# A change to a kernel

A Trainium2 kernel in raw Bass. Each change is traced through the code before it is run; then its result is given, and at the end why.

## The inputs

From the reference program:

~~~python
kernel_name = 'mk_cond_resid_d2_seqx_r2_08221c'
_drawn_inputs = setup_inputs
def setup_inputs(seed: int=0):
    np.random.seed(seed)
    _w = jnp.asarray
    def _rec_inputs():
        import jax
        import jax.numpy as jnp
        _rk = jax.random.key(seed)
        x = -0.0003929 + 0.9999 * jax.random.normal(jax.random.fold_in(_rk, 1), (4, 1024, 1024), jnp.float32)
        _lenS = 1024 - jax.random.randint(jax.random.fold_in(_rk, 7), (4,), 0, max(1, 1024 // 4) + 1, jnp.int32)
        _lenS2 = 1024 - jax.random.randint(jax.random.fold_in(_rk, 8), (4,), 0, max(1, 1024 // 4) + 1, jnp.int32)
        cond_2048 = 0.00782532 + 1.00527 * jax.random.normal(jax.random.fold_in(_rk, 11), (4, 1024), jnp.float32)
        return (x, cond_2048)
    x, cond_2048 = _rec_inputs()
    def _L0_cond_setup():
        import jax, jax.numpy as jnp
        import numpy as np
        HEADS = 16
        EPS = 1e-06
        def _rms_norm(x, g):
            xf = x.astype(jnp.float32)
            y = xf * jax.lax.rsqrt(jnp.mean(xf * xf, axis=-1, keepdims=True) + EPS)
            return y.astype(x.dtype) * g
        key = jax.random.key(seed)
        ks = jax.random.split(key, 6)
        b, n, dim, emb_dim = (4, 1024, 1024, 1024)
        d_head = dim // HEADS
        return {'x': jax.random.normal(ks[0], (b, n, dim), jnp.float32), 'emb': jax.random.normal(ks[1], (b, 1, emb_dim), jnp.float32), 'W_emb': jax.random.normal(ks[2], (emb_dim, 2 * dim), jnp.float32) * emb_dim ** (-0.5), 'b_emb': jnp.zeros((2 * dim,), jnp.float32), 'g_norm': jnp.ones((dim,), jnp.float32), 'W_qkv': jax.random.normal(ks[3], (dim, 3 * dim), jnp.float32) * dim ** (-0.5), 'g_q': jnp.ones((d_head,), jnp.float32), 'g_k': jnp.ones((d_head,), jnp.float32), 'W_out': jax.random.normal(ks[4], (dim, dim), jnp.float32) * dim ** (-0.5)}
    _L0_cond_all = _L0_cond_setup()
    _L0_cond_in = {k: v for k, v in _L0_cond_all.items() if k in ('W_emb', 'b_emb', 'g_norm', 'W_qkv', 'g_q', 'g_k', 'W_out')}
    del _L0_cond_all
    def _L1_cond_setup():
        import jax, jax.numpy as jnp
        import numpy as np
        key = jax.random.key(seed)
        k1, k2, k3 = jax.random.split(key, 3)
        B, L, D, K = (4, 2048, 1024, 4)
        x = jax.random.normal(k1, (B, L, D), dtype=jnp.float32)
        w = jax.random.normal(k2, (K, 1, D), dtype=jnp.float32) * 0.1
        b = jax.random.normal(k3, (D,), dtype=jnp.float32) * 0.1
        return {'x': x, 'w': w, 'b': b}
    _L1_cond_all = _L1_cond_setup()
    _L1_cond_in = {k: v for k, v in _L1_cond_all.items() if k in ('b',)}
    del _L1_cond_all
    return {'x': x, 'cond_2048': cond_2048, 'L0_cond_W_emb': _L0_cond_in['W_emb'], 'L0_cond_b_emb': _L0_cond_in['b_emb'], 'L0_cond_g_norm': _L0_cond_in['g_norm'], 'L0_cond_W_qkv': _L0_cond_in['W_qkv'], 'L0_cond_g_q': _L0_cond_in['g_q'], 'L0_cond_g_k': _L0_cond_in['g_k'], 'L0_cond_W_out': _L0_cond_in['W_out'], 'L1_cond_b': _L1_cond_in['b']}
def setup_inputs(seed=0):
    import zlib
    import numpy as np
    out = dict(_drawn_inputs(seed))
    spreads = {'L0_cond_b_emb': (0.0, 0.1),
     'L0_cond_g_norm': (1.0, 0.578),
     'L0_cond_g_q': (1.0, 0.6),
     'L0_cond_g_k': (1.0, 0.6)}
    factors = {}
    for name, (base, spread) in spreads.items():
        noise = np.random.default_rng([zlib.crc32(name.encode()), seed]).standard_normal(out[name].shape)
        drawn = base * np.exp(spread * noise) if base else spread * noise
        out[name] = jnp.asarray(drawn.astype(out[name].dtype))
    for name, factor in factors.items():
        out[name] = (out[name] * factor).astype(out[name].dtype)
    return out
~~~

## The kernel

This version passes the check below. Parts that the changes do not touch are left out, as marked.

~~~python
from contextlib import ExitStack
import numpy as np
import concourse.bass as bass
from concourse import mybir
P = 128
F32 = mybir.dt.float32
F16 = mybir.dt.float16
U32 = mybir.dt.uint32
I32 = mybir.dt.int32
ALU = mybir.AluOpType
ACT = mybir.ActivationFunctionType
AX = mybir.AxisListType
RMAX = bass.bass_isa.ReduceOp.max
EPS = 1e-6
DH = 64
# ... lines 16 to 18 left out
QKV_DOWN = 2.0 ** -16
QK_UP = 64.0
P_SHIFT = 12 * float(np.log(2.0))
EXPONENT = 0x7F800000
TINY = 1e-30
def need(eng, sem, count):
    if isinstance(count, int) and count <= 0:
        return
    eng.wait_ge(sem, count)
def dims(x, W_qkv):
    B, N, D = x.shape
# ... lines 30 to 32 left out
def bass_cond_attention_conv(nc, x, cond, W_emb, b_emb, g_norm, W_qkv, g_q, g_k, W_out, b_conv, out):
    B, N, D, K = dims(x, W_qkv)
    U = B * K
    with ExitStack() as ctx:
        def sb(name, shape, dt):
            return ctx.enter_context(nc.sbuf_tensor(name, shape, dt))
        const = dict(
            eye32=sb("eye32", [P, P], F32), eye16=sb("eye16", [P, P], F16),
# ... lines 41 to 47 stand in the diff
            l_scale=sb("l_scale", [P, 1], F32),
            taps=sb("taps", [P, B, K], F32), conv_b=sb("conv_b", [P, K], F32),
            power=sb("power", [P, 4 * K], F32),
        )
        w_dram = nc.dram_tensor("w_dram", [K, P, K, 2, 6 * DH], F16, kind="Internal").ap()
        xn_dram = nc.dram_tensor("xn_dram", [U - K, P, K * 2 * P], F16, kind="Internal").ap()
        o_dram = nc.dram_tensor("o_dram", [B * (K // 2) * K, P, 4 * P], F16, kind="Internal").ap()
# ... lines 55 to 57 left out
def prepare(nc, const, w_dram, mod_dram, x, cond, W_emb, b_emb, g_norm, W_qkv, g_q, g_k, W_out, b_conv):
    B, N, D, K = dims(x, W_qkv)
# ... lines 60 to 62 left out
    with ExitStack() as ctx:
        def sb(name, shape, dt):
            return ctx.enter_context(nc.sbuf_tensor(name, shape, dt))
        def psum(name, shape, dt):
            return ctx.enter_context(nc.psum_tensor(name, shape, dt))
        def sem(name):
            return ctx.enter_context(nc.semaphore(name))
# ... lines 70 to 136 left out
        def _(sp):
# ... lines 138 to 141 left out
            sp.dma_start(gq[:, 0, :], g_q.rearrange("(a d) -> a d", a=1).to_broadcast([P, DH])).then_inc(g_in, 16)
            sp.dma_start(gq[:, 1, :], g_k.rearrange("(a d) -> a d", a=1).to_broadcast([P, DH])).then_inc(g_in, 16)
# ... lines 144 to 160 left out
        def _(pool):
            nc.gpsimd.memset(const["eye32"][:], 0.0).then_inc(eye, 1)
# ... lines 163 to 169 left out
            nc.gpsimd.tensor_copy(const["eye16"][:], const["eye32"][:]).then_inc(eyed, 1)
# ... lines 171 to 175 left out
        def _(act):
            act.wait_ge(wo_scaled, 1)
            for c in range(K):
                nc.scalar.activation(const["wo"][:, c, 0, :], wo_raw[:, c, :], ACT.Copy,
                                     scale=wo_top[:, 3:4]).then_inc(wo_hi, 1)
            for c in range(K):
# ... lines 182 to 184 left out
                for j in range(3):
                    nc.scalar.activation(by_head(c, 0, j), raw_by_head(c, j), ACT.Copy,
                                         scale=wq_inv[:, c:c + 1]).then_inc(wq_hi, 1)
            act.wait_ge(emb_mm, K)
            nc.scalar.activation(ss_row[:], ps_row[:], ACT.Copy).then_inc(emb_row, 1)
        @block.tensor
        def _(pe):
            pe.wait_ge(small_in, 64)
            pe.wait_ge(eyed, 1)
            nc.tensor.transpose(ps_s[:, 0:rows], small[:], const["eye32"][0:rows, 0:rows]).then_inc(small_t, 1)
            pe.wait_ge(small_c, 1)
            cT = smallT[:, 0:B * K].rearrange("p (b c) -> p c b", c=K)
            for c in range(K):
                pe.wait_ge(emb_in[c % 2], 16 * (c // 2 + 1))
                for n in range(NE):
                    last = nc.tensor.matmul(ps_row[:, n * 512:(n + 1) * 512], cT[:, c, :],
                                            emb_w[:, c % 2, n * 512:(n + 1) * 512], start=(c == 0), stop=(c == K - 1))
                last.then_inc(emb_mm, 1)
            pe.wait_ge(emb_row, 1)
            for m in range(2 * K):
                last = nc.tensor.transpose(ps_t[:, m * B:(m + 1) * B], ss_row[:, m * P:(m + 1) * P],
                                           const["eye32"][0:B, 0:B])
            last.then_inc(emb_t, 1)
            pe.wait_ge(mod_done, 1)
            nc.tensor.transpose(ps_s[0:B * 2 * K, 0:P], wide[:].rearrange("p b i k -> p (b i k)"),
                                const["eye32"][:]).then_inc(mod_t, 1)
        @block.vector
        def _(v):
            steps = [0]
            def step(ins):
                steps[0] += 1
                ins.then_inc(dve, 1)
                v.wait_ge(dve, steps[0])
            def power_of_two(out, in_):
                step(nc.vector.tensor_scalar(in_, in_, TINY, None, ALU.max))
                step(nc.vector.tensor_scalar(out.bitcast(U32), in_.bitcast(U32), EXPONENT, None, ALU.bitwise_and))
# ... lines 221 to 223 left out
            step(nc.vector.tensor_tensor(const["g_qk"][:], gq[:, 0, :], gq[:, 1, :], ALU.mult))
            step(nc.vector.tensor_reduce(gmax[:, 0:1], const["g_qk"][:], axis=AX.X, op=ALU.max,
                                         apply_absolute_value=True))
            power_of_two(gmax[:, 1:2], gmax[:, 0:1])
            step(nc.vector.reciprocal(gmax[:, 2:3], gmax[:, 1:2]))
# ... lines 229 to 238 stand in the diff
                                             const["eye32"][:], ALU.add))
                step(nc.vector.tensor_reduce(wo_max[:, c:c + 1], wo_raw[:, c, :], axis=AX.X, op=ALU.max,
# ... lines 241 to 244 left out
            step(nc.vector.reciprocal(wo_top[:, 3:4], wo_top[:, 2:3]))
            nc.vector.tensor_scalar(wo_top[:, 3:4], wo_top[:, 3:4], W_UP, None, ALU.mult).then_inc(wo_scaled, 1)
# ... lines 247 to 251 left out
            for c in range(K):
# ... lines 253 to 257 left out
                nc.vector.tensor_scalar(wq_inv[:, c:c + 1], wq_inv[:, c:c + 1], W_UP, None,
                                        ALU.mult).then_inc(wq_scaled, 1)
                v.wait_ge(wq_scaled, c + 1)
                for j in range(3):
                    v.wait_ge(wq_hi, 3 * c + j + 1)
                    for h in range(2):
                        last = nc.vector.scalar_tensor_tensor(
# ... lines 265 to 267 left out
                last.then_inc(wq_lo, 1)
# ... lines 269 to 307 left out
            step(nc.vector.reciprocal(const["back"][:], const["y_scale"][:]))
            step(nc.vector.tensor_copy(const["taps"][:], smallT[:, 0:B * K].rearrange("p (b c) -> p b c", c=K)))
            step(nc.vector.tensor_scalar(const["taps"][:, B - 1, :], const["taps"][:, B - 1, :], 1.0, None, ALU.add))
            step(nc.vector.tensor_copy(const["conv_b"][:], smallT[:, row_cb:rows]))
def main(nc, const, w_dram, mod_dram, xn_dram, o_dram, x, W_qkv, out):
    B, N, D, K = dims(x, W_qkv)
    U = B * K
    NS = 2 * K
    HN = N // 2
    KH = K // 2
    NG = K // 2
# ... lines 319 to 325 stand in the diff
        def sb(name, shape, dt):
            return ctx.enter_context(nc.sbuf_tensor(name, shape, dt))
        def psum(name, shape, dt):
            return ctx.enter_context(nc.psum_tensor(name, shape, dt))
        def sem(name):
            return ctx.enter_context(nc.semaphore(name))
        w_sb = sb("w_sb", [P, K, 2, 6 * DH], F16)
        xn_sb = sb("xn_sb", [P, K, 2 * K, P], F16)
        stage = sb("stage", [P, 2, 2 * KH, 3 * DH], F32)
        x_in = sb("x_in", [P, D], F32)
        qk_pair = sb("qk_pair", [P, 2, 2, KH, 2 * DH], F16)
        stack = sb("stack", [P, 2, 4, N], F16)
        v_pair = sb("v_pair", [P, 2, 2 * K, 2 * DH], F16)
# ... lines 339 to 349 stand in the diff
        eye_x = sb("eye_x", [P, P], F32)
        one = sb("one", [P, 1], F32)
        y_now = sb("y_now", [P, 2], F32)
        yT = sb("yT", [P, 4, H + QG], F32)
        ends = sb("ends", [P, K, H], F32)
        acc = sb("acc", [P, 4, QG], F32)
        pair = sb("pair", [P, 2, D], F16)
        pairT = sb("pairT", [P, 2 * K, P], F16)
        rows = sb("rows", [P, 2, D], F32)
        neg = sb("neg", [P, NS], F32)
        bias = sb("bias", [P, NS], F32)
        total = sb("total", [P, 2 * NS], F32)
        ms = sb("ms", [P, 4 * KH], F32)
# ... lines 363 to 369 stand in the diff
        w_in = [sem(f"w_in{i}") for i in range(4)]
        xn_in = [sem(f"xn_in{i}") for i in range(K)]
# ... lines 372 to 398 left out
        max_done = sem("max_done")
        bias_done = sem("bias_done")
        exp_done = sem("exp_done")
        hi_done = sem("hi_done")
        lo_done = sem("lo_done")
# ... lines 404 to 416 stand in the diff
        oT_ld = sem("oT_ld")
        last_oT_ld = [sem(f"last_oT_ld{i}") for i in range(NG)]
# ... lines 419 to 439 left out
        def in_units(unit, eng, load_rows=None):
            for u in range(U):
                if load_rows and u % K == 0 and u // K + 1 < B:
                    load_rows(u // K + 1)
                unit(u, u % 2, qkv=u + 1 < U, xs=u + K < U, outs=u >= K, fins=u > K)
        last_oT = [xn_sb[:, 2 * i:2 * i + 2].rearrange("p a c n -> p (a c n)").rearrange(
            "p (c s n) -> p c s n", c=K, s=2) for i in range(NG)]
        last_xr = [w_sb[:].rearrange("p c s n -> p (c s n)").bitcast(F32)[:, i * D:(i + 1) * D].rearrange(
            "p (a n) -> p a n", a=2) for i in range(3)]
# ... lines 449 to 455 stand in the diff
            return NS * u + s
        def static(u):
            return isinstance(u, int)
        @block.sync
        def _(sp):
            def passed():
                sp.sem_inc(gate, 1)
            def load_rows(b):
                need(sp, x_mod, K * b)
                sp.dma_start(rows[:].rearrange("p i n -> p (i n)"),
                             mod_dram[b].rearrange("(a i) k p -> a (i k p)", a=1).to_broadcast([P, 2 * D])
# ... lines 467 to 502 left out
            def transpose_p(u, s):
                sp.wait_ge(lo_done, slot(u, s) + 1)
# ... lines 505 to 509 left out
            def store_o(u, g):
                sp.wait_ge(o_low, NG * u + g + 1)
                passed()
                sp.dma_start(o_dram[bass.ds((u // K) * (NG * K) + g * K + u % K, 1)].rearrange("a p n -> (a p) n"),
                             oT_pair[:].rearrange("p s n -> p (s n)")).then_inc(o_st, 16)
            def load_oT(T):
                need(sp, op_mm, 2 * T)
                passed()
                sp.wait_ge(o_st, 16 * (NG * (T + K - 1) + 2))
# ... lines 519 to 533 left out
            def unit(u, par, qkv, xs, outs, fins):
# ... lines 535 to 538 left out
                begun = not (static(u) and u == 0)
# ... lines 540 to 600 left out
            def load_last_oT(g):
                sp.wait_ge(o_st, 16 * (NG * (U - 1) + g + 1))
# ... lines 603 to 631 left out
        def _(pe):
            def score(u, p, par):
# ... lines 634 to 639 left out
                for i, j in ((0, 2), (0, 3), (1, 2)):
                    for n in range(2):
                        for h in range(2):
                            rows_ = slice(DH * h, DH * h + DH)
                            last = nc.tensor.matmul(scores[:, h, n * HN:(n + 1) * HN],
# ... lines 645 to 647 left out
                            if i == 1 and n == 1:
                                last.then_inc(qk_done, 1)
# ... lines 650 to 656 stand in the diff
                        pe.wait_ge(pT_in[4 * (g % 2) + i], 16 * (2 * u + g // 2 + 1))
                for c in range(part * KH, (part + 1) * KH):
                    for i, j in ((0, 0), (1, 0), (0, 1)):
# ... lines 660 to 681 stand in the diff
                    if t == 0:
                        need(pe, h_ev, 3 * w)
# ... lines 684 to 687 left out
                for c in range(2 * q0, 2 * q1):
                    if t == 0 and c % 2 == 0:
                        pe.wait_ge(w_in[c // 2], 16 * (w + 1))
                    for i, j in ((0, 0), (0, 1), (1, 0)):
                        last = nc.tensor.matmul(proj[:, t % 2, 0:6 * DH], xn_sb[:, t, i * K + c, :], w_sb[:, c, j, :],
                                                start=(c == 0 and i == j == 0), stop=(c == K - 1 and i == 1))
                if q1 == 4:
                    last.then_inc(qkv_mm, 1)
            def stacks(w, hf, j, bank, free):
# ... lines 697 to 700 left out
                for a in range(2):
                    for t in range(KH):
                        last = nc.tensor.transpose(f16_bank[:, a, t * P:(t + 1) * P], qk_pair[:, j, a, t, :],
                                                   const["eye16"][:])
                last.then_inc(h_tr, 1)
            def out_product(T, par, hh, i, oT_, xr_, free):
# ... lines 707 to 715 left out
                for a in range(2):
                    last = nc.tensor.matmul(dst[:, a * P:(a + 1) * P], xr_[:, a, (2 * hh + i) * P:(2 * hh + i + 1) * P],
                                            eye_x[:], start=False, stop=(a == 1))
                if i == 1:
                    last.then_inc(op_mm, 1)
            def out_transposes(T, hh, free):
                pe.wait_ge(cv, 16 * T + 8 * (hh + 1))
                need(pe, *free)
                for a in range(2):
                    for i in range(2):
                        last = nc.tensor.transpose(misc[:, (2 * a + i) * P:(2 * a + i + 1) * P],
                                                   acc[:, 2 * hh + i, a * P:(a + 1) * P], const["eye32"][:])
                last.then_inc(f_tr, 1)
            def unit(u, par, qkv, xs, outs, fins):
                w, T = u + 1, u - K
                begun = not (static(u) and u == 0)
                for p in range(K):
                    score(u, p, par)
                    if p % 2 == 0 and p >= 4:
# ... lines 735 to 744 stand in the diff
                    if qkv:
                        for t, q0, q1 in quarters[p]:
                            project(w, t, q0, q1, T - 1 if fins else None)
                    if outs and p >= 5:
                        free0 = ((oT_ld, 8 * (T - par) + 16), (xr_ld, 16 * (T + 1)), (eye_done, T - par + 2),
                                 (qkv_ev, K * w + 7) if qkv else (y_ev, 2 * T - 1))
                        free1 = ((h_ev, 3 * w + 2) if qkv else (y_ev, 2 * T),)
# ... lines 752 to 765 left out
                    elif p == 1 and begun:
                        attend(u - 1, 3, 1 - par, 0)
                    if qkv and not outs and p == 5:
# ... lines 769 to 773 left out
            stacks(0, 0, 1, proj[:, 1, :], (qkv_ev, K))
            stacks(0, 1, 1, misc[:], (h_ev, 1))
# ... lines 776 to 782 stand in the diff
                T = U - K + i
# ... lines 784 to 791 left out
        @block.scalar
# ... lines 793 to 810 stand in the diff
                if t % KH == 0:
                    need(act, h_lo, 2 * (w - 1) + hf + 1)
                    need(act, v_lo, 2 * (w - 1) + hf + 1)
                nc.scalar.activation(stage[:, hf, 2 * (t % KH):2 * (t % KH) + 2, :],
                                     proj[:, t % 2, 0:6 * DH].rearrange("p (h n) -> p h n", h=2), ACT.Copy,
                                     scale=QKV_DOWN).then_inc(qkv_ev, 1)
            def squares(w, hf, free):
# ... lines 818 to 820 left out
                nc.scalar.activation(square[:].rearrange("p (t n) -> p t n", n=2 * DH),
                                     stage[:, hf, :, 0:2 * DH], ACT.Square).then_inc(h_sq, 1)
            def high_halves(w, hf):
                act.wait_ge(h_n, 2 * (2 * w + hf) + 2)
                need(act, h_tr, 4 * w + 2 * hf)
                for j in range(2):
                    last = nc.scalar.activation(
                        qk_pair[:, j, 0].rearrange("p t (h d) -> p (t h) d", d=DH),
                        stage[:, hf, :, j * DH:(j + 1) * DH], ACT.Copy)
                last.then_inc(h_hi, 1)
            def high_values(w, par, hf):
                act.wait_ge(qkv_ev, K * w + (hf + 1) * KH)
                need(act, pv_done, NG * (w - 1))
                nc.scalar.activation(v_pair[:, par, 2 * KH * hf:2 * KH * (hf + 1), 0:DH],
                                     stage[:, hf, :, 2 * DH:3 * DH], ACT.Copy).then_inc(v_hi, 1)
            def read_stacks(w, par, hf, j, count, bank, done=h_ev):
                act.wait_ge(h_tr, 4 * w + count + 1)
                nc.scalar.activation(stack[:, par, 2 * j:2 * j + 2, hf * HN:(hf + 1) * HN],
                                     bank.bitcast(F16).rearrange("p (a n) -> p a n", a=2),
                                     ACT.Copy).then_inc(done, 1)
# ... lines 841 to 846 left out
            def x_high(v, buffer, pair_, free):
# ... lines 848 to 869 stand in the diff
                nc.scalar.activation(eye_x[:], const["eye32"][:], ACT.Copy,
                                     scale=y_now[:, 1:2]).then_inc(eye_done, 2)
            def read_y(T, scales, hh):
# ... lines 873 to 875 left out
                nc.scalar.activation(yT[:, 2 * hh:2 * hh + 2, H:H + QG],
                                     proj[:, hh, :].rearrange("p (m n) -> p m n", m=2), ACT.Copy,
                                     scale=y_now[:, 0:1]).then_inc(y_ev, 1)
            def read_out(T, hh):
                act.wait_ge(f_tr, 2 * T + hh + 1)
                nc.scalar.activation(fin(hh), misc[:], ACT.Copy).then_inc(f_ev, 1)
            def unit(u, par, qkv, xs, outs, fins):
# ... lines 883 to 892 stand in the diff
                        if xs:
                            x_square(v, par, 2, x_in[:], (x_ld, 16 * (u + 1)), pair[:, 1], (xT_in, 16 * u))
                    if p == 1 and qkv:
                        read_projection(w, 1)
                    if p == 2 and qkv:
                        read_projection(w, 2)
                    if p == 3 and qkv:
                        read_projection(w, 4)
                    if p == 5:
                        if qkv:
# ... lines 903 to 906 left out
                    if p == 6:
                        if outs:
                            read_y(T, T - par + 2, 0)
                        if qkv:
                            read_stacks(w, 1 - par, 0, 0, 0, misc[:])
                            read_stacks(w, 1 - par, 0, 1, 1, proj[:, 1, :])
                        if qkv and outs:
                            high_halves(w, 1)
                    if qkv and outs and p == 7:
                        read_stacks(w, 1 - par, 1, 1, 2, misc[:], k_ev)
# ... lines 917 to 933 stand in the diff
                        read_projection(w, 0)
                    if p == 1 and xs:
                        x_high(v, x_in[:], pair, (xT_in, 16 * u))
                    if p == 2:
                        if fins:
                            read_out(T - 1, 0)
                        if qkv:
                            read_projection(w, 3)
                            squares(w, 0, (x_lo, v + 1) if xs else (h_ss, 2 * w))
                    if p == 3 and qkv:
# ... lines 944 to 974 left out
            read_stacks(0, 0, 1, 0, 3, proj[:, 0, :])
# ... lines 976 to 986 stand in the diff
                for hh in range(2):
# ... lines 988 to 992 left out
        def _(pool):
            def half_power(w, hf):
                pool.wait_ge(h_ms, 2 * w + hf + 1)
                need(pool, h_n, 2 * (2 * w + hf))
                nc.gpsimd.tensor_tensor(rs[:], ms[:], const["power"][:, 0:4 * KH], ALU.pow).then_inc(h_pw, 1)
            def half_low(w, hf):
                pool.wait_ge(h_hi, 2 * w + hf + 1)
                for j in range(2):
                    last = nc.gpsimd.tensor_tensor(
# ... lines 1002 to 1004 left out
                last.then_inc(h_lo, 1)
            def low_values(w, par, hf):
                pool.wait_ge(v_hi, 2 * w + hf + 1)
                vp = v_pair[:, par, 2 * KH * hf:2 * KH * (hf + 1), :]
                nc.gpsimd.tensor_tensor(vp[:, :, DH:2 * DH], stage[:, hf, :, 2 * DH:3 * DH], vp[:, :, 0:DH],
                                        ALU.subtract).then_inc(v_lo, 1)
# ... lines 1011 to 1014 left out
                                        ALU.pow).then_inc(x_pw, 1)
# ... lines 1016 to 1049 stand in the diff
                if v < K:
                    x_power(v, v % 4, 4)
            for hf in range(2):
                half_power(0, hf)
# ... lines 1054 to 1077 stand in the diff
                                      misc[:].bitcast(F16).rearrange("p (a n) -> p a n", a=2)).then_inc(k_ev, 1)
            def sums(w, hf):
                n = 2 * w + hf
                dve.wait_ge(h_sq, n + 1)
                nc.vector.tensor_reduce(ms[:], square[:].rearrange("p (t d) -> p t d", d=DH), axis=AX.X,
                                        op=ALU.add).then_inc(h_ss, 1)
                dve.wait_ge(h_ss, n + 1)
                nc.vector.tensor_scalar(ms[:], ms[:], 1.0 / (DH * QK_UP ** 2), const["eps_u"][:, bass.ds(w, 1)],
                                        ALU.mult, ALU.add).then_inc(h_ms, 1)
            def normalise(w, hf):
# ... lines 1088 to 1091 left out
                nc.vector.tensor_tensor(qk_, qk_, r_, ALU.mult).then_inc(h_n, 1)
# ... lines 1093 to 1095 left out
                nc.vector.tensor_tensor(q_, q_, g_, ALU.mult).then_inc(h_n, 1)
            def x_mean(v, i, ring):
                dve.wait_ge(x_sq, v + 1)
                need(dve, x_pw, v - ring + 1)
                nc.vector.tensor_scalar(msx[:, i, 1:2], msx[:, i, 0:1], 1.0 / D, EPS, ALU.mult,
                                        ALU.add).then_inc(x_ms, 1)
            def x_multiply(v, i, buffer):
                dve.wait_ge(x_pw, v + 1)
                dve.wait_ge(rows_in, 16 * (v // K) + 16)
                nc.vector.scalar_tensor_tensor(out=buffer, in0=buffer, scalar=msx[:, i, 2:3], in1=rows[:, 0],
                                               op0=ALU.mult, op1=ALU.mult).then_inc(x_mul, 1)
# ... lines 1107 to 1131 stand in the diff
                for i, name in enumerate(("y_scale", "back")):
                    nc.vector.tensor_scalar(y_now[:, i:i + 1], one[:], const[name][:, bass.ds(T, 1)], None,
                                            ALU.mult).then_inc(y_set, 1)
            def convolve(T, par, hh, i):
# ... lines 1136 to 1141 left out
                nc.vector.tensor_scalar(yT[:, m, 0:H], ends[:, c, :], const["carry"][:, bass.ds(T, 1)], None,
                                        ALU.mult).then_inc(halo, 1)
                for k in range(TAPS - 1, -1, -1):
                    if k == TAPS - 1:
                        nc.vector.tensor_scalar(acc[:, m, :], yT[:, m, k:k + QG], const["taps"][:, k, c:c + 1],
                                                const["conv_b"][:, c:c + 1], ALU.mult, ALU.add).then_inc(cv, 1)
                        dve.wait_ge(halo, 2 * n + 1)
                        nc.vector.tensor_copy(ends[:, c, :], yT[:, m, QG:QG + H]).then_inc(halo, 1)
                        dve.wait_ge(halo, 2 * n + 2)
                    else:
                        dve.wait_ge(cv, 4 * n + TAPS - 1 - k)
                        nc.vector.scalar_tensor_tensor(out=acc[:, m, :], in0=yT[:, m, k:k + QG],
                                                       scalar=const["taps"][:, k, c:c + 1], in1=acc[:, m, :],
                                                       op0=ALU.mult, op1=ALU.add).then_inc(cv, 1)
            def unit(u, par, qkv, xs, outs, fins):
                w, v, T = u + 1, u + K, u - K
                begun = not (static(u) and u == 0)
# ... lines 1159 to 1176 stand in the diff
                        if fins:
                            convolve(T - 1, 1 - par, 1, 0)
                    if p == 3 and fins:
                        convolve(T - 1, 1 - par, 1, 1)
                    if p == 4 and qkv:
                        normalise(w, 0)
                    if p == 5 and qkv:
                        sums(w, 1)
                    if p == 6 and qkv and not outs:
                        normalise(w, 1)
                    if p == 7 and outs:
# ... lines 1188 to 1197 stand in the diff
                        x_multiply(v, par, x_in[:])
                    if p == 3 and qkv:
                        sums(w, 0)
                    if p == 5 and qkv and outs:
# ... lines 1202 to 1206 left out
            for v in range(K):
                x_mean(v, v % 4, 4)
                x_multiply(v, v % 4, first_x[v])
                x_shift(v, first_x[v])
            for hf in range(2):
# ... lines 1212 to 1224 stand in the diff
                        convolve(T, T % 2, hh, i)
_INS = ["x", "cond_2048", "L0_cond_W_emb", "L0_cond_b_emb", "L0_cond_g_norm", "L0_cond_W_qkv",
# ... lines 1227 to 1242 left out
~~~

## The check

Each version is built for the chip and then run in the instruction-level simulator with its race detector on. The run must end, and the outputs must be finite and agree with the reference within bounds. A version can fail by a data race, a semaphore race, a deadlock, NaN or inf, wrong values, a read of memory that it has not written, or a refusal by the build. The simulator fills memory that was never written with NaN and refuses most reads of bytes that still belong to an earlier tile.

## Change 1, to the kernel above

~~~diff
--- before.py
+++ after.py
@@ -41,7 +41,6 @@
             wo=sb("wo", [P, K, 2, D], F16),
             eps_u=sb("eps_u", [P, U], F32),
             back=sb("back", [P, U], F32),
-            sel=sb("sel", [4, 2 * DH], F16),
             y_scale=sb("y_scale", [P, U], F32),
             carry=sb("carry", [P, U], F32),
             g_qk=sb("g_qk", [P, DH], F32),
@@ -229,10 +228,6 @@
             step(nc.vector.tensor_scalar(const["g_qk"][:], const["g_qk"][:], gmax[:, 2:3], None, ALU.mult))
             step(nc.vector.tensor_scalar(const["l_scale"][:], gmax[:, 1:2], DH ** -0.5 / QK_UP ** 2, None, ALU.mult))
             v.wait_ge(eyed, 1)
-            step(nc.vector.tensor_tensor(
-                const["sel"][:].rearrange("p (h d) -> p h d", d=DH),
-                const["eye32"][0:4, 0:2].rearrange("p (h a) -> p h a", a=1).to_broadcast([4, 2, DH]),
-                const["eye32"][0:4, 2:4].rearrange("p (h a) -> p h a", a=1).to_broadcast([4, 2, DH]), ALU.add))
             for c in range(K):
                 v.wait_ge(wo_in[c % 2], 16 * (c // 2 + 1))
                 step(nc.vector.tensor_tensor(wo_raw[:, c, c * P:(c + 1) * P], wo_raw[:, c, c * P:(c + 1) * P],
@@ -319,7 +314,7 @@
     QG = 2 * P
     TAPS = B
     H = TAPS - 1
-    INV_UP = 2.0 ** 22
+    PROB_UP = 2.0 ** 15
     x_t = x.rearrange("b n d -> (b n) d")
     out_t = out.rearrange("b n d -> (b n) d")
     with ExitStack() as ctx:
@@ -339,11 +334,7 @@
         prob = sb("prob", [P, 2, N], F32)
         p_pair = sb("p_pair", [P, 4, 2, N], F16)
         pT = sb("pT", [P, 8, 2 * K, P], F16)
-        inv = sb("inv", [P, 2, 4], F32)
-        inv_pair = sb("inv_pair", [P, 2, 2, 4], F16)
-        inv_row = sb("inv_row", [4, QG], F16)
-        inv_all = sb("inv_all", [P, QG], F32)
-        oT = sb("oT", [P, QG], F32)
+        inv = sb("inv", [P, 2, 2], F32)
         oT_pair = sb("oT_pair", [P, 2, QG], F16)
         oT_in = sb("oT_in", [P, K, 2, QG], F16)
         xr = sb("xr", [P, 2, HN], F32)
@@ -363,7 +354,7 @@
         rs = sb("rs", [P, 4 * KH], F32)
         msx = sb("msx", [P, 4, 3], F32)
         scores = psum("scores", [P, 2, N], F32)
-        values = psum("values", [P, 512], F32)
+        values = psum("values", [P, 2, QG], F32)
         proj = psum("proj", [P, 2, 512], F32)
         misc = psum("misc", [P, 512], F32)
         gate = sem("gate")
@@ -404,13 +395,7 @@
         pT_in = [sem(f"pT_in{i}") for i in range(8)]
         pv_done = sem("pv_done")
         inv_rc = sem("inv_rc")
-        inv_hi = sem("inv_hi")
         inv_done = sem("inv_done")
-        inv_tr = sem("inv_tr")
-        inv_ev = sem("inv_ev")
-        all_mm = sem("all_mm")
-        all_ev = sem("all_ev")
-        o_done = sem("o_done")
         o_hi = sem("o_hi")
         o_low = sem("o_low")
         o_st = sem("o_st")
@@ -449,7 +434,6 @@
         first_x = [pT[:, i].rearrange("p c n -> p (c n)").bitcast(F32) for i in range(K)]
         first_pair = [p_pair[:, i] for i in range(4)]
         square = x_in
-        inv_bank = values[0:4, QG:QG + P].bitcast(F16)
         def fin(hh):
             return acc[:, 2 * hh:2 * hh + 2, :].rearrange("p m n -> p (m n)")
         def slot(u, s):
@@ -650,7 +634,7 @@
             def attend(u, g, par, part):
                 n = NG * u + g
                 if part == 0:
-                    pe.wait_ge(inv_ev, n + 1)
+                    need(pe, o_low, n - 1)
                     if g == 0:
                         pe.wait_ge(v_lo, 2 * u + 2)
                     for i in range(4):
@@ -660,22 +644,12 @@
                         for h in range(2):
                             first = 4 * (g % 2) + h
                             last = nc.tensor.matmul(
-                                values[DH * h:DH * h + DH, 0:QG].rearrange("p (a n) -> p a n", a=2),
+                                values[DH * h:DH * h + DH, g % 2, :].rearrange("p (a n) -> p a n", a=2),
                                 v_pair[:, par, 2 * c + h, DH * i:DH * i + DH],
                                 pT[:, first:first + 3:2, j * K + c, :],
                                 start=(c == 0 and i == j == 0), stop=(c == K - 1 and j == 1))
                 if part == 1:
                     last.then_inc(pv_done, 1)
-                    nc.tensor.matmul(values[:, QG:2 * QG], const["sel"][:], inv_row[:],
-                                     start=True, stop=True).then_inc(all_mm, 1)
-            def inverses(u, g):
-                n = NG * u + g
-                pe.wait_ge(inv_done, n + 1)
-                need(pe, o_done, n)
-                for a in range(2):
-                    last = nc.tensor.transpose(inv_bank[:, a * P:(a + 1) * P], inv_pair[:, g % 2, a, :],
-                                               const["eye16"][:])
-                last.then_inc(inv_tr, 1)
             def project(w, t, q0, q1, fins=None):
                 if q0 == 0:
                     need(pe, qkv_ev, K * w + t - 1)
@@ -735,10 +709,6 @@
                         attend(u, (p - 4) // 2, par, 1)
                     elif p % 2 == 0 and begun:
                         attend(u - 1, 2 + p // 2, 1 - par, 1)
-                    if p % 2 == 1 and p >= 3:
-                        inverses(u, (p - 3) // 2)
-                    elif p == 1 and begun:
-                        inverses(u - 1, 3)
                     if qkv and p == 7:
                         stacks(w, 1, 1, misc[:], (h_ev, 3 * w + 1))
                         stacks(w, 1, 0, proj[:, 0, :], (y_ev, 2 * T + 1) if outs else (qkv_ev, K * w + 7))
@@ -776,7 +746,6 @@
             stacks(0, 1, 0, proj[:, 0, :], (qkv_ev, K - 1))
             in_units(unit, pe)
             attend(U - 1, 2, 1, 1)
-            inverses(U - 1, 3)
             attend(U - 1, 3, 1, 0)
             attend(U - 1, 3, 1, 1)
             for i in range(K):
@@ -793,18 +762,22 @@
         def _(act):
             def exponent(u, p, h, par):
                 s = 2 * p + h
+                act.wait_ge(max_done, slot(u, s) + 1)
+                nc.scalar.activation(bias[:, s:s + 1], neg[:, s:s + 1], ACT.Copy,
+                                     scale=const["l_scale"][:, 0:1]).then_inc(bias_done, 1)
+                need(act, lo_done, slot(u, s) - 1)
                 act.wait_ge(bias_done, slot(u, s) + 1)
-                need(act, lo_done, slot(u, s) - 1)
-                if s % 4 == 0:
-                    need(act, inv_done, NG * u + s // 4 - 7)
+                if h == 0:
+                    need(act, inv_done, slot(u, s) - 2 * NS + 2)
                 nc.scalar.activation(prob[:, h, :], scores[:, h, :], ACT.Exp, bias=bias[:, s:s + 1],
                                      scale=const["l_scale"][:, 0:1],
                                      accum_out=total[:, par * NS + s:par * NS + s + 1]).then_inc(exp_done, 1)
             def high(u, p, h):
                 s = 2 * p + h
-                act.wait_ge(exp_done, slot(u, s) + 1)
+                act.wait_ge(inv_done, slot(u, s) + 1)
                 need(act, pT_in[(s + 4) % 8], 16 * (2 * u + (s + 4) // 8))
-                nc.scalar.activation(p_pair[:, s % 4, 0, :], prob[:, h, :], ACT.Copy).then_inc(hi_done, 1)
+                nc.scalar.activation(p_pair[:, s % 4, 0, :], prob[:, h, :], ACT.Copy,
+                                     scale=inv[:, p % 2, h:h + 1]).then_inc(hi_done, 1)
             def read_projection(w, t):
                 hf = t // KH
                 act.wait_ge(qkv_mm, K * w + t + 1)
@@ -848,22 +821,12 @@
                 act.wait_ge(x_mod, v + 1)
                 need(act, *free)
                 nc.scalar.activation(pair_[:, 0], buffer, ACT.Copy).then_inc(x_hi, 1)
-            def inverse_rows(u, g):
-                n = NG * u + g
-                act.wait_ge(inv_tr, n + 1)
-                need(act, all_mm, n)
-                nc.scalar.activation(inv_row[:], inv_bank, ACT.Copy).then_inc(inv_ev, 1)
-            def read_inverses(u, g):
-                n = NG * u + g
-                act.wait_ge(all_mm, n + 1)
-                need(act, o_done, n)
-                nc.scalar.activation(inv_all[:], values[:, QG:2 * QG], ACT.Copy,
-                                     scale=1.0 / INV_UP).then_inc(all_ev, 1)
             def o_high(u, g):
                 n = NG * u + g
-                act.wait_ge(o_done, n + 1)
+                act.wait_ge(pv_done, n + 1)
                 need(act, o_st, 16 * n)
-                nc.scalar.activation(oT_pair[:, 0], oT[:], ACT.Copy).then_inc(o_hi, 1)
+                nc.scalar.activation(oT_pair[:, 0], values[:, g % 2, :], ACT.Copy,
+                                     scale=1.0 / PROB_UP).then_inc(o_hi, 1)
             def scaled_eye(T):
                 act.wait_ge(y_set, T + 2)
                 need(act, op_mm, 2 * T)
@@ -883,10 +846,6 @@
                 w, v, T = u + 1, u + K, u - K
                 begun = not (static(u) and u == 0)
                 for p in range(K):
-                    if p % 2 == 1 and p >= 3:
-                        inverse_rows(u, (p - 3) // 2)
-                    elif p == 1 and begun:
-                        inverse_rows(u - 1, 3)
                     if p == 0:
                         if fins:
                             read_y(T - 1, T + par, 1)
@@ -917,17 +876,13 @@
                     exponent(u, p, 0, par)
                     exponent(u, p, 1, par)
                     if p % 2 == 0 and p >= 4:
-                        read_inverses(u, (p - 4) // 2)
+                        o_high(u, (p - 4) // 2)
                     elif p % 2 == 0 and begun:
-                        read_inverses(u - 1, 2 + p // 2)
+                        o_high(u - 1, 2 + p // 2)
                     high(u, p, 0)
                     high(u, p, 1)
                     if qkv and not outs and p == 6:
                         high_halves(w, 1)
-                    if p % 2 == 0 and p >= 4:
-                        o_high(u, (p - 4) // 2)
-                    elif p % 2 == 0 and begun:
-                        o_high(u - 1, 2 + p // 2)
                     if qkv and p == 7:
                         read_stacks(w, 1 - par, 1, 0, 3, proj[:, 0, :])
                     if p == 0 and qkv:
@@ -976,11 +931,8 @@
             high_values(0, 0, 1)
             in_units(unit, act)
             read_y(U - K - 1, U - K, 1)
-            read_inverses(U - 1, 2)
             o_high(U - 1, 2)
-            inverse_rows(U - 1, 3)
             scaled_eye(U - K)
-            read_inverses(U - 1, 3)
             o_high(U - 1, 3)
             for i in range(K):
                 T = U - K + i
@@ -1016,34 +968,23 @@
             def x_low(v, buffer, pair_):
                 pool.wait_ge(x_hi, v + 1)
                 nc.gpsimd.tensor_tensor(pair_[:, 1], buffer, pair_[:, 0], ALU.subtract).then_inc(x_lo, 1)
-            def o_lower(u, g):
-                pool.wait_ge(o_hi, NG * u + g + 1)
-                nc.gpsimd.tensor_tensor(oT_pair[:, 1], oT[:], oT_pair[:, 0], ALU.subtract).then_inc(o_low, 1)
             def unit(u, par, qkv, xs, outs, fins):
                 w, v = u + 1, u + K
                 begun = not (static(u) and u == 0)
                 for p in range(K):
                     if p == 0 and xs:
                         x_power(v, par, 2)
-                    if p == 1 and begun:
-                        o_lower(u - 1, 2)
                     if p == 2 and xs:
                         x_low(v, x_in[:], pair)
-                    if p == 3 and begun:
-                        o_lower(u - 1, 3)
                     if p == 4 and qkv:
                         half_power(w, 0)
                         half_low(w, 0)
                         low_values(w, 1 - par, 0)
-                    if p == 5:
-                        o_lower(u, 0)
-                        if qkv:
-                            half_power(w, 1)
+                    if p == 5 and qkv:
+                        half_power(w, 1)
                     if p == 6 and qkv:
                         half_low(w, 1)
                         low_values(w, 1 - par, 1)
-                    if p == 7:
-                        o_lower(u, 1)
             for v in range(K + 2):
                 if v >= 2:
                     x_low(v - 2, first_x[v - 2], first_pair[(v - 2) % 4])
@@ -1054,24 +995,21 @@
                 half_low(0, hf)
                 low_values(0, 0, hf)
             in_units(unit, pool)
-            for g in range(2, 4):
-                o_lower(U - 1, g)
         @block.vector
         def _(dve):
             def maximum(u, p, h):
                 s = 2 * p + h
                 n = slot(u, s)
                 dve.wait_ge(qk_done, n + 1)
+                need(dve, bias_done, n - NS + 1)
                 nc.vector.tensor_reduce(neg[:, s:s + 1], scores[:, h, :], axis=AX.X, op=ALU.max,
                                         negate=True).then_inc(max_done, 1)
-                dve.wait_ge(max_done, n + 1)
-                nc.vector.tensor_scalar(bias[:, s:s + 1], neg[:, s:s + 1], const["l_scale"][:, 0:1], P_SHIFT,
-                                        ALU.mult, ALU.add).then_inc(bias_done, 1)
             def low(u, p, h):
                 s = 2 * p + h
                 dve.wait_ge(hi_done, slot(u, s) + 1)
-                nc.vector.tensor_tensor(p_pair[:, s % 4, 1, :], prob[:, h, :], p_pair[:, s % 4, 0, :],
-                                        ALU.subtract).then_inc(lo_done, 1)
+                nc.vector.scalar_tensor_tensor(out=p_pair[:, s % 4, 1, :], in0=prob[:, h, :],
+                                               scalar=inv[:, p % 2, h:h + 1], in1=p_pair[:, s % 4, 0, :],
+                                               op0=ALU.mult, op1=ALU.subtract).then_inc(lo_done, 1)
             def read_keys(w, par):
                 dve.wait_ge(h_tr, 4 * w + 3)
                 nc.vector.tensor_copy(stack[:, par, 2:4, HN:2 * HN],
@@ -1107,25 +1045,19 @@
             def x_shift(v, buffer):
                 dve.wait_ge(x_mul, v + 1)
                 nc.vector.tensor_tensor(buffer, buffer, rows[:, 1], ALU.add).then_inc(x_mod, 1)
-            def invert(u, g, par):
-                n = NG * u + g
-                dve.wait_ge(exp_done, slot(u, 4 * g) + 4)
-                need(dve, inv_tr, n - 1)
-                col = par * NS + 4 * g
-                nc.vector.reciprocal(inv[:, g % 2, :], total[:, col:col + 4]).then_inc(inv_rc, 1)
-                dve.wait_ge(inv_rc, n + 1)
-                one_ = inv[:, g % 2, :].rearrange("p (a h) -> p a h", a=2)
-                nc.vector.tensor_scalar(inv_pair[:, g % 2, :, 0:2], one_, INV_UP, None, ALU.mult).then_inc(inv_hi, 1)
-                dve.wait_ge(inv_hi, n + 1)
-                nc.vector.scalar_tensor_tensor(out=inv_pair[:, g % 2, :, 2:4], in0=one_, scalar=INV_UP,
-                                               in1=inv_pair[:, g % 2, :, 0:2], op0=ALU.mult,
-                                               op1=ALU.subtract).then_inc(inv_done, 1)
-            def scale_values(u, g):
-                n = NG * u + g
-                dve.wait_ge(all_ev, n + 1)
-                dve.wait_ge(pv_done, n + 1)
-                need(dve, o_low, n)
-                nc.vector.tensor_tensor(oT[:], values[:, 0:QG], inv_all[:], ALU.mult).then_inc(o_done, 1)
+            def invert(u, p, par, h0, h1):
+                s = 2 * p
+                dve.wait_ge(exp_done, slot(u, s) + h1)
+                nc.vector.reciprocal(inv[:, p % 2, h0:h1], total[:, par * NS + s + h0:par * NS + s + h1]
+                                     ).then_inc(inv_rc, h1 - h0)
+                dve.wait_ge(inv_rc, slot(u, s) + h1)
+                nc.vector.tensor_scalar(inv[:, p % 2, h0:h1], inv[:, p % 2, h0:h1], PROB_UP, None,
+                                        ALU.mult).then_inc(inv_done, h1 - h0)
+            def o_lower(u, g):
+                dve.wait_ge(o_hi, NG * u + g + 1)
+                nc.vector.scalar_tensor_tensor(out=oT_pair[:, 1], in0=values[:, g % 2, :], scalar=1.0 / PROB_UP,
+                                               in1=oT_pair[:, 0], op0=ALU.mult,
+                                               op1=ALU.subtract).then_inc(o_low, 1)
             def set_scale(T):
                 need(dve, y_ev, 2 * T)
                 need(dve, eye_done, T)
@@ -1159,18 +1091,15 @@
                 for p in range(K):
                     maximum(u, p, 0)
                     maximum(u, p, 1)
-                    if p == 0:
-                        if xs:
-                            x_mean(v, par, 2)
-                        if begun:
-                            invert(u - 1, 3, 1 - par)
+                    if not outs:
+                        invert(u, p, par, 0, 1)
+                    if p == 0 and xs:
+                        x_mean(v, par, 2)
                     if p == 1:
                         if fins:
                             convolve(T - 1, 1 - par, 0, 1)
                         if xs:
                             x_shift(v, x_in[:])
-                    if p in (2, 4, 6):
-                        invert(u, p // 2 - 1, par)
                     if p == 2:
                         if outs and par == 0:
                             set_scale(T)
@@ -1188,10 +1117,11 @@
                         convolve(T, par, 0, 0)
                     elif p == 7 and qkv:
                         read_keys(w, 1 - par)
+                    invert(u, p, par, 0 if outs else 1, 2)
                     if p % 2 == 0 and p >= 4:
-                        scale_values(u, (p - 4) // 2)
+                        o_lower(u, (p - 4) // 2)
                     elif p % 2 == 0 and begun:
-                        scale_values(u - 1, 2 + p // 2)
+                        o_lower(u - 1, 2 + p // 2)
                     low(u, p, 0)
                     low(u, p, 1)
                     if p == 0 and xs:
@@ -1212,13 +1142,12 @@
                 sums(0, hf)
                 normalise(0, hf)
             in_units(unit, dve)
-            invert(U - 1, 3, 1)
-            scale_values(U - 1, 2)
+            o_lower(U - 1, 2)
             set_scale(U - K)
             convolve(U - K - 1, 1, 0, 1)
             for i in range(2):
                 convolve(U - K - 1, 1, 1, i)
-            scale_values(U - 1, 3)
+            o_lower(U - 1, 3)
             for T in range(U - K, U):
                 for hh in range(2):
                     for i in range(2):
~~~

### Trace

1. The diff in order.
   - `sel` and its DVE build go; `INV_UP` becomes `PROB_UP = 2**15`.
   - `inv` becomes `[P,2,2]`; `inv_pair`, `inv_row`, `inv_all`, `oT` go.
   - `values` becomes `[P,2,QG]` F32.
   - Seven semaphores go (`inv_hi`, `inv_tr`, `inv_ev`, `all_mm`, `all_ev`, `o_done`, `all` users), and `inv_bank` goes.
   - PE: `attend` waits on `o_low` at `n - 1` and writes `values[..., g % 2, :]`; `inverses` and the broadcast matmul go.
   - ACT: computes `bias`; `high` scales by `inv`; `o_high` reads `values` directly.
   - Pool: `o_lower` goes.
   - DVE: `maximum` no longer writes `bias`; `low` and `invert` change; `o_lower` reads `values`; the tails are rearranged.

2. Does the bias hand-over keep its order? For u=0, s=0, DVE raises `max_done` to 1, ACT waits for 1, writes `bias`, raises `bias_done`, waits for 1, then runs Exp. At u=1, s=0, n=16, DVE waits `bias_done` 1 before rewriting `neg[:,0]`. ACT rewrites `bias[:,0]` behind its own earlier Exp, whose result it also awaited through `inv_done` in `high`. This hand-over closes.

3. Are `prob` and `total` free when written? Exp at slot 2 needs `lo_done` 1, which is slot 0, the previous user of `prob[:,0]`. `total` column par*16+s was last used 32 slots back. At slot 32 with h=0 the wait is `inv_done` 2, covering both halves of that pair. Slot 510 waits 480, the same relation. Both close.

4. Do the `invert` counts match? Without `outs`, u=0, p=0, the first call waits `exp_done` 1, raises `inv_rc` to 1, waits 1, and raises `inv_done` to 1. The second goes to 2. With `outs`, u=8, slot 128, one call waits `exp_done` 130, raises `inv_rc` by 2 from 128 to 130, and does the same for `inv_done`. ACT waits 129 and 130 there. The counts agree at both forms and at the last pair, 510 to 512.

5. Does `low` read a stale `inv` on DVE? The Trainium skill's VectorE page says the drain does not protect a same-engine read of a fresh scalar. `low` waits `hi_done` slot+1, and `high` waited `inv_done` slot+1 before that. The chain passes through ACT and covers the scalar. Rewriting `inv[:, p % 2]` two p later follows `low` of that slot, which followed `high`. No hole.

6. Values: Exp of score minus maximum is at most 1, the row total is at least 1, so prob*inv is at most 32768, under fp16's 65504. `high` rounds the scaled product to fp16 and `low` subtracts it from the same product. The result is scaled down by 2**-15 in both `o_high` and `o_lower`. Numerically sound.

7. Deadlock in one p? ACT issues both exponents, then `o_high`, then both `high`. DVE issues both maxima, `invert`, `o_lower`, and both `low`. `exponent(p,1)` needs only the previous p's lows. `o_high(u,0)` at p=4 waits for group 0's `pv_done`, issued by PE at p=4 after score(4); that needs no p=4 high. Group 2's first part needs `o_low` of group 0, made at p=4. No cycle shows in the printed lines.

8. `oT_pair`: `o_high` n waits `o_st` 16*n, and store n-1 followed `o_low` n. Thus half 0 is not overwritten under `o_lower`, and half 1 is written only after that `o_high`. Closed.

9. Where do the two halves of `values` lie? Per partition 2 * 256 * 4 = 2048 bytes, exactly one PSUM bank. `g % 2 == 0` takes bytes 0–1023 and `g % 2 == 1` takes 1024–2047 of the same bank. The PE output covers partitions 0–63 and 64–127, so all four quadrants. Scores (4 banks), values (1), proj (2) and misc (1) fill all 8.

10. Does the start flag of one group harm the other? It clears only the written bits of the bank. Group n-1 has issued its last matmul, since PE completes them in order, and its data stay. No accumulation is lost.

11. Can PE write group n while ACT or DVE reads group n-1? `need(pe, o_low, n - 1)` requires groups 0..n-2 lowered, so it says nothing about n-1. The old code was tighter: `attend` waited `inv_ev` n+1, behind `inverses`, which waited `o_done` n; every earlier reader of the bank had finished. Those waits left with the block.

12. The tail, with U=32. PE issues `attend(31,2,1,1)`, raising `pv_done` to 127, then directly `attend(31,3,1,0)`. Group 3 has n=127 and waits `o_low` 126, which is group 1 of unit 31. It also waits `pT_in[4..7]` for slots 12–15, which rest on `lo_done` and the transposing DMAs. Meanwhile `o_high(31,2)` waits `pv_done` 127 and reads `values[:,0,:]`; `o_lower(31,2)` follows on DVE. Group 3's matmuls write `values[:,1,:]`.

13. Does another wait order those? The tail `o_high` and `o_lower` of group 2 come after the unit's last `low`, while the slot 15 transpose needs that `low` but not those two. PE has no wait on `o_hi` or `o_low` 127 before `attend(31,3,...)`. SP lines 540–600 are left out; a transpose queued behind store 126 would be needed to hide this, and nothing printed shows one. Bytes are disjoint, bank and quadrants are the same.

14. The Trainium skill's PSUM page states that a TensorE write together with a ScalarE or VectorE read on one bank and quadrant is a collision, even at disjoint columns, and that guarding must go by bank. The same gap appears at p=5, where `attend(u,1,...)` with n=1 in unit 0 has no `o_low` wait at all.

15. Weighing: counts, scalar ordering, ranges and progress all hold. The remaining fault is the two-half use of one bank, with PE free to write group n beside the readers of n-1. It is a bank conflict if the detector judges by bank, and the tail makes overlap in time likely too. The forecast is a race report of that kind; the remaining doubt is the hidden SP order and whether disjoint bytes in a bank are tolerated.

Verdict before the run: it fails with a data race (chance of passing: 33 in 100).

### Result

The version failed with a data race.

~~~text
PsumBankConflict: PSUM bank conflict (core 0): PE WRITE(values) and the earlier DVE READ(values) both use PSUM bank 4, partitions 0-31, and nothing orders them: the earlier instruction is DVE instruction #235 and engine PE is only synchronized with DVE instructions through #228.
Prior Instruction I-34652 : DVE TensorScalarPtr wait:S[o_hi]>=1 out=[dt.float16@oT_pair_set+256:[[512, 128], [1, 256]]] in=[dt.float32@values_set:[[512, 128], [1, 256]], 0.000030517578125, dt.float16@oT_pair_set:[[512, 128], [1, 256]]] op0=AluOpType.mult reverse0=False op1=AluOpType.subtract reverse1=False apply_transpose=False is_tensor_scalar_addr=False is_scalar_tensor_tensor=True is_tensor_tensor_scan=False negate_second_output=False  update:S[o_low]++1
Current Instruction I-5294 :  PE Matmult wait:S[pT_in7]>=16 out=[dt.float32@values_set+256:[[512, 64], [1, 256]]] in=[dt.float16@pT_set+8192:[[16384, 128], [4096, 2], [1, 128]], dt.float16@v_pair_set:[[4096, 128], [1, 64]]] start_tensor_calc=True stop_tensor_calc=False tile_size=(128, 64) tile_position=(0, 0) 
~~~

## Trying a fix

Step 11 already found it; steps 9 and 14 give the bank rule. DVE #235, group 0's `o_lower`, reads `values` bank 4; PE's `values_set+256` is group 1, whose `need(pe, o_low, n - 1)` waits for nothing. A full PSUM leaves no second bank, so the count must be `n`.

~~~diff
--- before.py
+++ after.py
@@ -635,5 +635,5 @@
                 n = NG * u + g
                 if part == 0:
-                    need(pe, o_low, n - 1)
+                    need(pe, o_low, n)
                     if g == 0:
                         pe.wait_ge(v_lo, 2 * u + 2)
~~~

With count `n`, PE writes group n only after group n-1's `o_lower`, which itself follows `o_high`, so both readers have left the bank. The new risk is a deadlock. However, the removed `inverses` waited for `o_done` n, raised by DVE at the same even p, and `inv_ev` already sat behind `o_high`; the tail matches too. Some doubt remains over left-out SP order, and a second fault may have been hidden. Chance of passing: 84 in 100.

The patched version passed the check.

The pass confirms the order by bank: with `need(pe, o_low, n)` the patched version (not run on a chip) ends, with no deadlock and no second fault that the check reports. The fault is cured. What it gives up is PE filling one half of `values` while the other half is still read; the rest of the change stays.

## Why change 1 failed

The rule is that PSUM is guarded by bank and quadrant, not by address: between two engines, disjoint columns of one bank and quadrant still need order. It comes from the Trainium skill's PSUM page, and the check applies it. Before the change, `need(pe, o_done, n)` in `inverses` and then the wait for `inv_ev` n+1 in `attend` kept PE behind every earlier reader. By that page a chip would be harmed if the accesses overlap in time: `PSUM_COLLISION`, and readers mostly getting wrong data.

The trace in hindsight. Steps 9, 11 and 14 decided it: one bank, a wait that omits group n-1, and n=1 in unit 0 with no `o_low` wait at all. Step 14 placed that call at p=5, a line left out. Step 1 is false in "Seven semaphores go": the diff removes six. Step 13 is false in "`o_high` and `o_lower` of group 2 come after the unit's last `low`": `o_high` runs on ACT behind the last `high`, with no printed wait on that `low`. The result settles that disjoint bytes in one bank are not tolerated and that no unseen SP order covers n=1. The tail pair at n=127 was not reported; the patched version closes it by waiting for `o_low` 127.

To carry over. When a change double-buffers a PSUM tensor and loosens a wait from n to n - 1, add up the bytes: two halves that share a 2 KiB bank and a 32-partition quadrant still need order between any two engines, so PE's write of one half must be ordered against every ACT and DVE access to the other.
